# A change to a kernel

A Trainium2 kernel in raw Bass. Each change is traced through the code before it is run; then its result is given, and at the end why.

## The inputs

From the reference program:

~~~python
kernel_name = 'mk_gnn_preln_d4_gnn_r8_f9f6a8'
~~~

The reference program's inputs, by name, type and shape:

~~~text
x: float32 [12500, 32]
src: int32 [212500]
dst: int32 [212500]
edge_attr3_2x32: float32 [212500, 2, 32]
edge_attr_32: float32 [212500, 32]
edge_attr_4: float32 [212500, 4]
edge_weight: float32 [212500]
L0_gnn_attn_w: float32 [64]
L2_gnn_W1: float32 [32, 32]
L2_gnn_b1: float32 [32]
L2_gnn_W2s: float32 [32, 64]
L2_gnn_b2s: float32 [64]
L2_gnn_W2d: float32 [32, 64]
L2_gnn_b2d: float32 [64]
L2_gnn_attn: float32 [1, 2, 32]
L3_gnn_W1: float32 [32, 64]
L3_gnn_b1: float32 [64]
L3_gnn_W2: float32 [64, 256]
L3_gnn_b2: float32 [256]
L3_gnn_si_w0: float32 [8, 8]
L3_gnn_si_w1: float32 [8, 8]
~~~

## The kernel

This version passes the check below. Parts that the changes do not touch are left out, as marked.

~~~python
from contextlib import ExitStack, contextmanager
import concourse.bass as bass
from concourse import mybir
F32 = mybir.dt.float32
I32 = mybir.dt.int32
BF16 = mybir.dt.bfloat16
ALU = mybir.AluOpType
ACT = mybir.ActivationFunctionType
AX = mybir.AxisListType
P = 128
N_NODES, F = 12500, 32
N_EDGES = 212500
J = -(-N_NODES // P)
NP = P * J
C = 1664
EP = P * C
T = 52
NB = C // T
NPAIR = NB // 2
RING = 16
W0 = F + 2
HF = 2 * F
MUL = 8
MM = MUL * MUL
MLP = 64
WN = 4 * MM
KB = 13
LT = 7
LSTEPS = J // LT // 2
GT = 4
NG = T // GT
ZCH = C * HF // NB
BIG = 1e38
EPS = 1e-5
TABLES_STORED = [16, 32, 64, 80]
assert EP >= N_EDGES + P and C % T == 0 and NB % RING == 0 and C % (2 * KB) == 0 and J % (2 * LT) == 0 and T % GT == 0
EDGE_PARTS = {"src": (0, 1), "dst": (1, 2), "edge_weight": (2, 3), "edge_attr4": (3, 7), "edge_attr3": (7, 7 + HF)}
EDGE_W = 7 + HF
class Steps:
    def __init__(self, engine, semaphore):
        self.engine, self.semaphore = engine, semaphore
        self.count, self.turn = 0, 0
    def then_wait(self, instruction):
        instruction.then_inc(self.semaphore, 1)
        self.count += 1
        self.engine.wait_ge(self.semaphore, self.turn + self.count)
    @contextmanager
    def loop(self, turns, per_turn):
        start = self.count
        with self.engine.Fori(0, turns) as i:
            self.turn = i * per_turn
            yield i
            assert self.count - start == per_turn, self.count - start
        self.turn, self.count = 0, start + turns * per_turn
def bc(ap, shape, axis):
    return ap.unsqueeze(axis).to_broadcast(shape)
def flat(t):
    return t[:, :, :].rearrange("p a b -> p (a b)")
def build(nc, given, out, stop=4):
    ctx = ExitStack()
    with ctx:
        ctx.enter_context(nc.allow_non_contiguous_dma(reason="one index or scalar for each row or node"))
        def sb(name, shape, dt=F32):
            return ctx.enter_context(nc.sbuf_tensor(name, shape, dt))
        def sem(name):
            return ctx.enter_context(nc.semaphore(name))
        def dram(name, shape, dt=F32):
            return nc.dram_tensor(name, shape, dt).ap()
        tab = [dram("tab0", (NP, W0)), dram("tab1", (NP, F)), dram("tab2_src", (NP, HF)), dram("tab3", (NP, F))]
        tab2_dst = dram("tab2_dst", (NP, HF))
        sums = [dram("sums0", (EP, W0)), dram("sums1", (EP, F)), dram("sums2", (EP, F)), dram("sums3", (EP, F))]
# ... lines 72 to 80 left out
        by_node = lambda ap: ap.rearrange("(p j) w -> p j w", j=J)
        row = lambda ap: ap.rearrange("(o n) -> o n", o=1)
        x_sb = sb("x_sb", [P, J, F])
        h_sb = sb("h_sb", [P, J, F])
        h_flat = flat(h_sb)[:, 0:C]
        fetched = sb("fetched", [P, J * W0])
# ... lines 87 to 97 left out
        before = sb("before", [P, P])
        after = sb("after", [P, P])
# ... lines 100 to 107 left out
        node_idx = sb("node_idx_sb", [P, 3, J], I32)
        has_edges = sb("has_edges", [P, J])
        stat = sb("stat", [P, 4, J])
# ... lines 111 to 119 left out
        arena_n = (left() if callable(left) else left) // 4 - 16
        arena = sb("arena", [P, arena_n])
        at = [0]
        def take(n, *shape, dt=F32):
            v = arena[:, at[0]:at[0] + n]
            at[0] += n
            assert at[0] <= arena_n, (at[0], arena_n)
            v = v.bitcast(dt) if dt != F32 else v
            if len(shape) == 2:
                v = v.rearrange("p (a b) -> p a b", b=shape[1])
            if len(shape) == 3:
                v = v.rearrange("p (a b c) -> p a b c", b=shape[1], c=shape[2])
            return v
# ... lines 133 to 142 left out
        at[0] = at_sums
# ... lines 144 to 146 left out
        at[0] = 0
# ... lines 148 to 157 left out
        at[0] = at_ring
# ... lines 159 to 168 left out
        at[0] = 0
# ... lines 170 to 173 left out
        l1_carry = take(F)
        l1_zero = take(ZCH)
        at[0] = 0
# ... lines 177 to 184 left out
        l2_tabs = take(J * P, J, P)
# ... lines 186 to 188 left out
        at[0] = at_mid
# ... lines 190 to 195 left out
        at[0] = at_mid
# ... lines 197 to 201 left out
        at[0] = at_free
# ... lines 203 to 213 left out
        l3_msg = take(T * F, T, F)
        l3_sums = [take(T * F, T, F) for _ in range(2)]
        l3_carry = take(F)
        bank = [ctx.enter_context(nc.psum_tensor(f"bank{n}", [P, 2, 512], F32)) for n in range(4)]
        def layer_sems(n, single, double=""):
            d = {m: sem(f"l{n}_{m}") for m in ("rows_free sums_ready " + single).split()}
            return d | {m: [sem(f"l{n}_{m}{s}") for s in range(2)] for m in ("idx_loaded gathered stored " + double).split()}
        step = sem("dve_step")
        S = {n: sem(n) for n in """x_loaded dst_loaded attn_loaded w_loaded iota_made pool_tick var_ready std_ready x_ready
        x_updated x_stored table_ready zero_ready zero_stored diag_ready rows_ready onehot_made0 onehot_made1 onehot_used0
        onehot_used1 hist_done cnt_ready prefix_done node_idx_ready node_idx_stored node_idx_loaded
        order_known table_stored carry_done fix_fetched fix_ready fix_scattered nodes_fetched""".split()}
        SORT = {n: sem("sort_" + n) for n in """targets_ready row_ready cursor_fetched place_ready placed order_loaded
        column_ready moved0 moved1 moved2 ef_turned ef_ready stored dve_step tick""".split()}
        L0 = layer_sems(0, "target_scattered target_loaded first_fetched last_ready max_rows_ready diff_ready exp_done "
                           "scale_ready")
        L1 = layer_sems(1, "target_zeroed", "edge_loaded")
        L2 = layer_sems(2, "target_scattered row_fetched target_loaded target_used logits_ready dst_loaded diags_ready "
                           "rows_ready diff_ready exp_ready ends_ready others_ready alpha_ready inputs_ready ones_ready "
                           "msg_free", "edge_loaded logits_stored z_loaded scaled exp_done z_used")
        L2M = L2 | {"rows_free": L2["msg_free"]}
        L3 = layer_sems(3, "ones_ready", "edge_loaded mlp_loaded h_done h_taken w_done w_taken")
        LIN = {m: [sem(f"linear_{m}{s}") for s in range(2)] for m in "staged transposed t_ready done taken".split()}
        block = ctx.enter_context(nc.Block())
        def store_sums(engine, L, n, bufs, b, s):
            engine.wait_ge(L["sums_ready"], b + 1)
            engine.dma_start(by_edge(sums[n])[:, bass.ds(b * T, T), :], bufs[s]).then_inc(L["stored"][s], 16)
        def load_edges(engine, is_unsorted, to, name, part, done, free=None, count=0):
            with engine.If(is_unsorted == 0):
                rows = part(given[name])
                if free:
                    engine.wait_ge(free, count)
                engine.dma_start(to, rows).then_inc(done, 16)
            with engine.Else():
                a, b = EDGE_PARTS[name]
                rows = part(by_rank[:, a:b])
                if free:
                    engine.wait_ge(free, count)
                engine.dma_start(to.bitcast(F32), rows).then_inc(done, 16)
        def wait_moved(engine, columns):
            for n in range(3):
                engine.wait_ge(SORT[f"moved{n}"], columns * 32)
        def know_order(engine):
            engine.wait_ge(S["order_known"], 1)
            return engine.value_load(unsorted_i[0:1, 0:1], min_val=0, max_val=1)
        @block.sync
        def _(sp):
# ... lines 261 to 287 left out
            def load_idx(L, idx, b, s, turn):
                load_edges(sp, is_unsorted, idx[s], "src", lambda ap: by_edge(ap)[:, bass.ds(b * T, T), 0],
                           L["idx_loaded"][s], L["gathered"][s], turn * (16 * T))
# ... lines 291 to 302 left out
                for s in range(2):
                    load_idx(L0, l0_idx, 2 * i + s, s, i)
            def finish():
                if stop == 3:
                    for s in range(2):
                        sp.wait_ge(LIN["taken"][s], 2 * LSTEPS)
                else:
                    sp.wait_ge(S["x_updated"], min(stop, 3))
                sp.wait_ge(S["w_loaded"], 16 * 11)
                if stop > 1:
                    sp.wait_ge(L1["target_zeroed"], 16 * NB)
                sp.dma_start(by_node(out), x_sb[:, :, :]).then_inc(S["x_stored"], 16)
                sp.wait_ge(S["x_stored"], 16)
            if stop == 1:
                return finish()
            def edge_blocks(L, idx, edge, name, sums_bufs, n, more=None):
                def loads(b, s, turn):
                    load_idx(L, idx, b, s, turn)
                    load_edges(sp, is_unsorted, edge[s], name, lambda ap: by_edge(ap)[:, bass.ds(b * T, T), :],
                               L["edge_loaded"][s], L["rows_free"], b + 1)
                    if more:
                        more(b, s)
                for s in range(2):
                    loads(s, s, 0)
                with sp.Fori(1, NPAIR) as i:
                    for s in range(2):
                        loads(2 * i + s, s, i)
                        store_sums(sp, L, n, sums_bufs, 2 * i + s - 2, s)
                for s in range(2):
                    store_sums(sp, L, n, sums_bufs, NB - 2 + s, s)
            sp.wait_ge(S["x_ready"], 2)
            sp.dma_start(by_node(tab[1]), h_sb[:, :, :]).then_inc(S["table_stored"], 16)
            edge_blocks(L1, l1_idx, [w.unsqueeze(2) for w in l1_w], "edge_weight", l1_sums, 1)
            if stop == 2:
                return finish()
            for s in range(2):
                sp.wait_ge(LIN["taken"][s], LSTEPS)
            sp.dma_start(by_node(tab2_dst), l2_tabs[:, :, HF:P]).then_inc(S["table_stored"], 16)
            sp.dma_start(by_node(tab[2]), l2_tabs[:, :, 0:HF]).then_inc(S["table_stored"], 16)
            def l2_loads(b, s, turn):
                load_idx(L2, l2_idx, b, s, turn)
                load_edges(sp, is_unsorted, l2_edge[s], "edge_attr3", lambda ap: by_edge(ap)[:, bass.ds(b * T, T), :],
                           L2["edge_loaded"][s], L2["logits_stored"][s], turn * 16)
            def l2_target_load(b):
                sp.wait_ge(L2["target_used"], b)
                sp.dma_start(l2_target, by_edge(fill2)[:, bass.ds(b * T, T), :]).then_inc(L2["target_loaded"], 16)
            def l2_logits_store(b, s):
                sp.wait_ge(L2["logits_ready"], b + 1)
                sp.dma_start(by_edge(logits_dram)[:, bass.ds(b * T, T), :], l2_edge[s]).then_inc(L2["logits_stored"][s], 16)
# ... lines 352 to 369 left out
            def l2_z_load(b, s, turn):
                sp.wait_ge(L2["z_used"][s], turn)
                sp.dma_start(l2_z[s], by_edge(logits_dram)[:, bass.ds(b * T, T), :]).then_inc(L2["z_loaded"][s], 16)
# ... lines 373 to 382 left out
            def mlp_load(b, s):
                part = lambda ap: ap[:, bass.ds(b * (T * P), T * P)]
                with sp.If(is_unsorted == 0):
                    sp.dma_start(l3_ef[s], part(given["ef_t"])).then_inc(L3["mlp_loaded"][s], 16)
                with sp.Else():
                    sp.dma_start(l3_ef[s], part(by_rank_ef)).then_inc(L3["mlp_loaded"][s], 16)
            sp.wait_ge(S["x_ready"], 4)
            sp.dma_start(by_node(tab[3]), h_sb[:, :, :]).then_inc(S["table_stored"], 16)
            edge_blocks(L3, l3_idx, l3_sh, "edge_attr4", l3_sums, 3, mlp_load)
            finish()
        @block.gpsimd
        def _(pool):
# ... lines 395 to 399 left out
            def gather(to, table, idx, done):
                pool.indirect_dma_start(out=to, out_offset=None, in_=table,
                                        in_offset=bass.IndirectOffsetOnAxis(ap=idx, axis=0)).then_inc(done, 16)
            def scatter(to, rows, idx, done, last):
                pool.indirect_dma_start(out=to, out_offset=bass.IndirectOffsetOnAxis(ap=idx, axis=0), in_=rows,
                                        in_offset=None, bounds_check=last, oob_is_err=False).then_inc(done, 16)
            def tick(n, count=S["pool_tick"]):
                pool.wait_ge(count, n)
                pool.tensor_tensor(ticks[:, 0:1], ticks[:, 0:1], ticks[:, 1:2], ALU.add).then_inc(count, 1)
            def finish_layer(n, L, width):
                for s in range(2):
                    pool.wait_ge(L["stored"][s], 16 * NPAIR)
                buf = row_fix[:, 0:width]
                gather(buf, sums[n], first_end_i[:, 0:1], S["fix_fetched"])
                pool.wait_ge(S["fix_ready"], n + 1)
                scatter(sums[n], buf, first_end_i[:, 0:1], S["fix_scattered"], EP - 1)
                pool.wait_ge(S["fix_scattered"], 16 * (n + 1))
                for j in range(J):
                    gather(fetched[:, j * width:(j + 1) * width], sums[n], node_idx[:, 0, j:j + 1], S["nodes_fetched"])
            def gather_blocks(n, L, rows, idx):
                with pool.Fori(0, NPAIR) as i:
                    for s in range(2):
                        pool.wait_ge(L["idx_loaded"][s], i * 16 + 16)
                        pool.wait_ge(L["rows_free"], 2 * i + s + 1)
                        tick(2 * i + s + ticked[0])
                        for t in range(T):
                            gather(rows[s][:, t, :], tab[n], idx[s][:, t:t + 1], L["gathered"][s])
                ticked[0] += NB
# ... lines 428 to 473 left out
            finish_layer(1, L1, F)
            if stop == 2:
                return
            for s in range(2):
                pool.wait_ge(LIN["taken"][s], LSTEPS)
            for j in range(J):
                scatter(fill2, l2_tabs[:, j, HF:P], node_idx[:, 1, j:j + 1], L2["target_scattered"], EP - 1)
            pool.wait_ge(S["table_stored"], TABLES_STORED[2])
            gather(row_fix[:, 0:HF], tab2_dst, dst_first_i[:, 0:1], L2["row_fetched"])
            pool.wait_ge(L2["row_fetched"], 16)
# ... lines 484 to 501 left out
            finish_layer(3, L3, F)
        @block.scalar
        def _(act):
            def std(n):
                act.wait_ge(S["var_ready"], n + 1)
                act.activation(stat[:, 2, :], stat[:, 1, :], ACT.Sqrt).then_inc(S["std_ready"], 1)
            def linear_act(turns):
                with act.Fori(0, LSTEPS) as i:
                    for s in range(2):
                        act.wait_ge(LIN["transposed"][s], i + turns)
                        act.activation(lin_in[s], h_sb[:, bass.ds((2 * i + s) * LT, LT), :], ACT.Copy)\
                           .then_inc(LIN["staged"][s], 1)
                    for s in range(2):
                        act.wait_ge(LIN["transposed"][s], i + turns + 1)
                        act.wait_ge(LIN["done"][s], i + turns)
                        act.activation(lin_t[s][0:F, :], flat(bank[s])[0:F, 0:LT * P], ACT.Copy).then_inc(LIN["t_ready"][s], 1)
            std(0)
            act.wait_ge(S["x_ready"], 1)
            act.activation(l0_table[:, :, 0:F], h_sb[:, :, :], ACT.Copy).then_inc(S["table_ready"], 1)
            is_unsorted = know_order(act)
            act.wait_ge(S["node_idx_ready"], 1)
# ... lines 523 to 539 left out
            act.activation(l0_common[:, 2:3], l0_common[:, 1:2], ACT.Exp).then_inc(L0["exp_done"], 1)
            act.wait_ge(L0["scale_ready"], 2)
            act.activation(diag[:, 3, :], diag[:, 2, :], ACT.Exp).then_inc(L0["exp_done"], 1)
            if stop == 1:
                return
            std(1)
            act.wait_ge(S["zero_ready"], 2)
            fill2_rows = fill2.rearrange("(p k) w -> p (k w)", k=C)
            with act.Fori(0, NB) as n:
                act.dma_start(fill2_rows[:, bass.ds(n * ZCH, ZCH)], l1_zero).then_inc(L1["target_zeroed"], 16)
            if stop == 2:
                return
            std(2)
            act.wait_ge(S["x_ready"], 3)
            linear_act(0)
            act.wait_ge(L2["diff_ready"], 1)
            act.activation(l2_logit, l2_m, ACT.Exp).then_inc(L2["exp_ready"], 1)
            with act.Fori(0, NPAIR) as i:
                for s in range(2):
                    act.wait_ge(L2["scaled"][s], 2 * i + 2)
                    act.activation(l2_z[s], l2_z[s], ACT.Exp).then_inc(L2["exp_done"][s], 1)
            act.wait_ge(L2["inputs_ready"], 1)
            linear_act(LSTEPS)
            if stop == 3:
                return
            std(3)
            act.wait_ge(S["x_ready"], 4)
            linear_act(2 * LSTEPS)
            with act.Fori(0, NPAIR) as i:
                for n in range(2 * NG):
# ... lines 570 to 575 left out
        def _(pe):
# ... lines 577 to 614 left out
            def carry(L, last_sums):
                pe.wait_ge(L["rows_free"], NB + 2)
                pe.matmul(bank[3][:, 0, 0:F], from_left[:, :], last_sums, start=True, stop=True).then_inc(S["carry_done"], 1)
            def linear_pe(cols, depth, turns):
                m = cols.shape[1]
                with pe.Fori(0, LSTEPS) as i:
                    for s in range(2):
                        pe.wait_ge(LIN["staged"][s], i + turns + 1)
                        pe.wait_ge(LIN["t_ready"][s], i + turns)
                        for j in range(LT):
                            last = pe.transpose(flat(bank[s])[0:F, j * P:(j + 1) * P], lin_in[s][:, j, :], ident[:, :])
                        last.then_inc(LIN["transposed"][s], 1)
                    for s in range(2):
                        pe.wait_ge(LIN["t_ready"][s], i + turns + 1)
                        pe.wait_ge(LIN["taken"][s], i + turns)
                        for j in range(LT):
                            last = pe.matmul(flat(bank[2 + s])[:, j * m:(j + 1) * m], lin_t[s][0:depth, j * P:(j + 1) * P],
                                             cols, start=True, stop=True)
                        last.then_inc(LIN["done"][s], 1)
            carry(L1, l1_carry)
            if stop == 2:
                return
            pe.wait_ge(S["w_loaded"], 16 * 11)
            pe.wait_ge(L2["ones_ready"], 2)
            linear_pe(w_node[0:F + 1, 0:P], F + 1, 0)
            for n in range(4):
                pe.wait_ge(L2["diags_ready"], n + 1)
                pe.matmul(bank[n][:, 0, 0:P], ones[:, :], diag[:, n, :], start=True, stop=True).then_inc(L2["rows_ready"], 1)
            pe.wait_ge(L2["ends_ready"], 1)
# ... lines 644 to 654 left out
                def hidden(n):
                    q, turn = n % 2, i * NG + n // 2
                    s, g = divmod(n, NG)
                    if g == 0:
                        pe.wait_ge(L3["mlp_loaded"][s], i * 16 + 16)
                    pe.wait_ge(L3["h_taken"][q], turn)
                    pe.matmul(bank[q][0:MLP, 0, :], w_mlp1[0:F, 0:MLP], l3_ef[s][:, g * GT * P:(g + 1) * GT * P],
                              start=True, stop=True).then_inc(L3["h_done"][q], 1)
# ... lines 663 to 675 left out
        def _(v):
            dve = Steps(v, step)
            run = dve.then_wait
            def layer_norm(n):
                sq = fetched[:, 0:J * F].rearrange("p (j f) -> p j f", f=F)
                run(v.tensor_reduce(stat[:, 0, :], x_sb[:, :, :], AX.X, ALU.add))
                run(v.tensor_scalar(stat[:, 0, :], stat[:, 0, :], 1.0 / F, None, ALU.mult))
                run(v.tensor_tensor(h_sb[:, :, :], x_sb[:, :, :], bc(stat[:, 0, :], [P, J, F], 2), ALU.subtract))
                run(v.tensor_tensor(sq, h_sb[:, :, :], h_sb[:, :, :], ALU.mult))
                run(v.tensor_reduce(stat[:, 1, :], sq, AX.X, ALU.add))
                v.tensor_scalar(stat[:, 1, :], stat[:, 1, :], 1.0 / F, EPS, ALU.mult, ALU.add).then_inc(S["var_ready"], 1)
                v.wait_ge(S["std_ready"], n + 1)
                run(v.reciprocal(stat[:, 3, :], stat[:, 2, :]))
                v.scalar_tensor_tensor(h_sb[:, :, :], h_sb[:, :, :], 0.0, bc(stat[:, 3, :], [P, J, F], 2),
                                       ALU.max, ALU.mult).then_inc(S["x_ready"], 1)
                v.wait_ge(S["x_ready"], n + 1)
            def start_blocks(L, carry):
                v.memset(carry, 0.0).then_inc(L["rows_free"], 2)
            def scan_block(L, rows, to, carry, b, turn, s):
                v.wait_ge(L["stored"][s], turn * 16)
                v.wait_ge(L["rows_free"], b + 2)
                for f in range(F):
                    ins = v.tensor_tensor_scan(to[:, :, f], cont[:, bass.ds(b * T, T)], rows[:, :, f], carry[:, f:f + 1],
                                               ALU.mult, ALU.add)
                ins.then_inc(L["sums_ready"], 1)
                v.wait_ge(L["sums_ready"], b + 1)
                v.tensor_copy(carry, to[:, T - 1, :]).then_inc(L["rows_free"], 1)
            def finish_sums(n):
                v.wait_ge(S["carry_done"], n + 1)
                v.wait_ge(S["fix_fetched"], 16 * (n + 1))
                v.tensor_tensor(row_fix[:, 0:F], row_fix[:, 0:F], bank[3][:, 0, 0:F], ALU.add).then_inc(S["fix_ready"], 1)
                v.wait_ge(S["nodes_fetched"], 16 * J * (n + 1))
                y = fetched[:, 0:J * F].rearrange("p (j f) -> p j f", f=F)
                run(v.tensor_tensor(y, y, bc(has_edges[:, :], [P, J, F], 2), ALU.mult))
                return y
            def linear_add(turns):
                with v.Fori(0, LSTEPS) as i:
                    for s in range(2):
                        v.wait_ge(LIN["done"][s], i + turns + 1)
                        got = flat(bank[2 + s])[:, 0:LT * F].rearrange("p (j f) -> p j f", f=F)
                        to = x_sb[:, bass.ds((2 * i + s) * LT, LT), :]
                        v.tensor_tensor(to, to, got, ALU.add).then_inc(LIN["taken"][s], 1)
                for s in range(2):
                    v.wait_ge(LIN["taken"][s], turns + LSTEPS)
            v.memset(l0_zero, 0.0).then_inc(S["zero_ready"], 1)
            run(v.memset(ones[:, :], 1.0))
            run(v.memset(zero_b, 0.0))
# ... lines 723 to 739 left out
            v.wait_ge(S["rows_ready"], 2)
            v.tensor_scalar(unsorted_i[:, :], bank[1][:, 1, 0:1], 0.0, None, ALU.is_gt).then_inc(S["order_known"], 1)
            v.wait_ge(S["x_loaded"], 16)
            layer_norm(0)
            v.wait_ge(S["attn_loaded"], 32)
            prod = fetched[:, 0:J * F].rearrange("p (j f) -> p j f", f=F)
            run(v.tensor_tensor(prod, h_sb[:, :, :], bc(attn_bc[:, 0, 0:F], [P, J, F], 1), ALU.mult))
            run(v.tensor_reduce(l0_table[:, :, F], prod, AX.X, ALU.add))
            run(v.tensor_tensor(prod, h_sb[:, :, :], bc(attn_bc[:, 0, F:2 * F], [P, J, F], 1), ALU.mult))
# ... lines 749 to 882 left out
            v.wait_ge(S["carry_done"], 1)
            v.scalar_tensor_tensor(row_fix[:, 0:F + 1], row_fix[:, 0:F + 1], own_weight, bank[3][:, 0, 0:F + 1],
                                   ALU.mult, ALU.add).then_inc(S["fix_ready"], 1)
            v.wait_ge(S["nodes_fetched"], 16 * J)
            y = fetched[:, 0:J * W0].rearrange("p (j w) -> p j w", w=W0)
            run(v.reciprocal(stat[:, 0, :], y[:, :, F]))
            run(v.tensor_tensor(stat[:, 0, :], stat[:, 0, :], has_edges[:, :], ALU.mult))
            run(v.tensor_tensor(y[:, :, 0:F], y[:, :, 0:F], bc(stat[:, 0, :], [P, J, F], 2), ALU.mult))
            v.tensor_tensor(x_sb[:, :, :], x_sb[:, :, :], y[:, :, 0:F], ALU.add).then_inc(S["x_updated"], 1)
            v.wait_ge(S["x_updated"], 1)
            if stop == 1:
                return
            start_blocks(L1, l1_carry)
            v.memset(l1_zero, 0.0).then_inc(S["zero_ready"], 1)
            layer_norm(1)
            with dve.loop(NPAIR, 2) as i:
                for s in range(2):
                    v.wait_ge(L1["edge_loaded"][s], i * 16 + 16)
                    v.wait_ge(L1["gathered"][s], i * (16 * T) + 16 * T)
                    run(v.tensor_tensor(l1_rows[s], l1_rows[s], bc(l1_w[s], [P, T, F], 2), ALU.mult))
                    scan_block(L1, l1_rows[s], l1_sums[s], l1_carry, 2 * i + s, i, s)
            y = finish_sums(1)
            v.tensor_tensor(x_sb[:, :, :], x_sb[:, :, :], y, ALU.add).then_inc(S["x_updated"], 1)
            v.wait_ge(S["x_updated"], 2)
            if stop == 2:
                return
            v.wait_ge(L1["target_zeroed"], 16 * NB)
            for s in range(2):
                v.memset(lin_t[s][F:F + 1, :], 1.0).then_inc(L2["ones_ready"], 1)
            start_blocks(L2, l2_target_carry)
            layer_norm(2)
            with v.Fori(0, LSTEPS) as i:
                for s in range(2):
                    v.wait_ge(LIN["done"][s], i + 1)
                    got = flat(bank[2 + s])[:, 0:LT * P].rearrange("p (j f) -> p j f", f=P)
                    v.tensor_scalar(l2_tabs[:, bass.ds((2 * i + s) * LT, LT), :], got, 1.0, None, ALU.mult)\
                     .then_inc(LIN["taken"][s], 1)
            with dve.loop(NPAIR, 12) as i:
                for s in range(2):
                    b = 2 * i + s
                    rows, edge = l2_rows[s], l2_edge[s]
# ... lines 924 to 1003 left out
                    v.tensor_tensor(l2_msg, z[:, :, 0, :], z[:, :, 1, :], ALU.add).then_inc(L2["z_used"][s], 1)
                    v.wait_ge(L2["z_used"][s], i + 1)
                    scan_block(L2M, l2_msg, l2_sums[s], l2_carry, 2 * i + s, i, s)
            y = finish_sums(2)
            v.tensor_tensor(h_sb[:, :, :], h_sb[:, :, :], y, ALU.add).then_inc(L2["inputs_ready"], 1)
            linear_add(LSTEPS)
            if stop == 3:
                return
            start_blocks(L3, l3_carry)
            for q in range(2):
                v.memset(l3_h[q][MLP:MLP + 1, :], 1.0).then_inc(L3["ones_ready"], 1)
            v.wait_ge(S["w_loaded"], 16 * 11)
            v.tensor_scalar(w_node[0:F, P + F:P + 2 * F], w_node[0:F, P + F:P + 2 * F], MUL ** -0.5, None, ALU.mult)\
             .then_inc(L3["ones_ready"], 1)
            layer_norm(3)
            linear_add(2 * LSTEPS)
            with dve.loop(NPAIR, 2 * (8 + 2 * NG)) as i:
                for s in range(2):
                    rows, sh = l3_rows[s], l3_sh[s]
# ... lines 1023 to 1059 left out
                        ins = v.tensor_tensor(vec[:, :, :, m], vec[:, :, :, m], l3_red[:, 1 + m, :, :], ALU.add)
                    run(ins)
                    scan_block(L3, l3_msg, l3_sums[s], l3_carry, 2 * i + s, i, s)
            y = finish_sums(3)
            v.tensor_tensor(x_sb[:, :, :], x_sb[:, :, :], y, ALU.add).then_inc(S["x_updated"], 1)
def layout(inputs):
    import numpy as np
    def padded(name, rows, value=0):
        v = np.asarray(inputs[name])
        to = np.full((rows,) + v.shape[1:], value, v.dtype)
        to[:v.shape[0]] = v
        return to.reshape(rows, -1)
    def same(name):
        return np.ascontiguousarray(inputs[name])
    def by_output(w):
        w = w.reshape(-1, 4, MUL, MUL).transpose(0, 1, 3, 2)
        both = np.concatenate([w[:, 0], w[:, 3]], axis=2)
        return np.concatenate([v.reshape(len(w), -1) for v in (both, w[:, 1], w[:, 2])], axis=1)
    si = np.zeros((F, F), np.float32)
    si[:MUL, :MUL] = inputs["L3_gnn_si_w0"]
    for m in range(3):
        si[MUL + m::3, MUL + m::3] = inputs["L3_gnn_si_w1"]
    ef = padded("edge_attr_32", EP)
    return {
        "x": padded("x", NP),
        "src": padded("src", EP),
        "dst": padded("dst", EP, N_NODES),
        "edge_weight": padded("edge_weight", EP),
        "edge_attr4": padded("edge_attr_4", EP),
        "edge_attr3": padded("edge_attr3_2x32", EP),
        "ef": ef,
        "ef_t": np.ascontiguousarray(ef.reshape(P, C, F).transpose(2, 1, 0)).reshape(F, C * P),
        "attn0": same("L0_gnn_attn_w"),
        "attn2": same("L2_gnn_attn").reshape(HF),
        "W2s": same("L2_gnn_W2s"), "b2s": same("L2_gnn_b2s"),
        "W2d": same("L2_gnn_W2d"), "b2d": same("L2_gnn_b2d"),
        "W1": same("L2_gnn_W1"), "b1": same("L2_gnn_b1"),
        "si": si,
        "mlp_W1": same("L3_gnn_W1"), "mlp_b1": same("L3_gnn_b1"),
        "mlp_W2": np.ascontiguousarray(by_output(same("L3_gnn_W2"))),
        "mlp_b2": np.ascontiguousarray(by_output(same("L3_gnn_b2")[None])[0]),
    }
def kernel(**inputs):
    import concourse.bacc as bacc
    from concourse.bass_utils import run_bass_kernel_spmd
    arrays = layout(inputs)
    nc = bacc.Bacc("TRN2", target_bir_lowering=False, num_devices=1)
    aps = {n: nc.dram_tensor(f"in_{n}", v.shape, mybir.dt.from_np(v.dtype), kind="ExternalInput").ap()
           for n, v in arrays.items()}
    out = nc.dram_tensor("out_x", (NP, F), F32, kind="ExternalOutput").ap()
    build(nc, aps, out)
    r = run_bass_kernel_spmd(nc, [{f"in_{n}": v for n, v in arrays.items()}], core_ids=[0])
    return r.results[0]["out_x"][:N_NODES]
~~~

## The check

Each version is built for the chip and then run in the instruction-level simulator with its race detector on. The run must end, and the outputs must be finite and agree with the reference within bounds. A version can fail by a data race, a semaphore race, a deadlock, NaN or inf, wrong values, a read of memory that it has not written, or a refusal by the build. The simulator fills memory that was never written with NaN and refuses most reads of bytes that still belong to an earlier tile.

## Change 1, to the kernel above

~~~diff
--- before.py
+++ after.py
@@ -32,7 +32,9 @@
 ZCH = C * HF // NB
 BIG = 1e38
 EPS = 1e-5
-TABLES_STORED = [16, 32, 64, 80]
+CHUNK = 2 * LT
+NORMS = [0, 1, 1 + LSTEPS, 1 + 2 * LSTEPS]
+TABLES_STORED = [16, 16 * (1 + LSTEPS), 16 * (1 + 3 * LSTEPS), 16 * (1 + 4 * LSTEPS)]
 assert EP >= N_EDGES + P and C % T == 0 and NB % RING == 0 and C % (2 * KB) == 0 and J % (2 * LT) == 0 and T % GT == 0
 EDGE_PARTS = {"src": (0, 1), "dst": (1, 2), "edge_weight": (2, 3), "edge_attr4": (3, 7), "edge_attr3": (7, 7 + HF)}
 EDGE_W = 7 + HF
@@ -214,6 +216,8 @@
         l3_msg = take(T * F, T, F)
         l3_sums = [take(T * F, T, F) for _ in range(2)]
         l3_carry = take(F)
+        at[0] = arena_n - 3 * CHUNK * F
+        chunk_x, chunk_h, chunk_sq = (take(CHUNK * F, CHUNK, F) for _ in range(3))
         bank = [ctx.enter_context(nc.psum_tensor(f"bank{n}", [P, 2, 512], F32)) for n in range(4)]
         def layer_sems(n, single, double=""):
             d = {m: sem(f"l{n}_{m}") for m in ("rows_free sums_ready " + single).split()}
@@ -222,7 +226,7 @@
         S = {n: sem(n) for n in """x_loaded dst_loaded attn_loaded w_loaded iota_made pool_tick var_ready std_ready x_ready
         x_updated x_stored table_ready zero_ready zero_stored diag_ready rows_ready onehot_made0 onehot_made1 onehot_used0
         onehot_used1 hist_done cnt_ready prefix_done node_idx_ready node_idx_stored node_idx_loaded
-        order_known table_stored carry_done fix_fetched fix_ready fix_scattered nodes_fetched""".split()}
+        order_known table_stored carry_done fix_fetched fix_ready fix_scattered nodes_fetched0 nodes_fetched1""".split()}
         SORT = {n: sem("sort_" + n) for n in """targets_ready row_ready cursor_fetched place_ready placed order_loaded
         column_ready moved0 moved1 moved2 ef_turned ef_ready stored dve_step tick""".split()}
         L0 = layer_sems(0, "target_scattered target_loaded first_fetched last_ready max_rows_ready diff_ready exp_done "
@@ -303,16 +307,22 @@
                 for s in range(2):
                     load_idx(L0, l0_idx, 2 * i + s, s, i)
             def finish():
-                if stop == 3:
-                    for s in range(2):
-                        sp.wait_ge(LIN["taken"][s], 2 * LSTEPS)
-                else:
-                    sp.wait_ge(S["x_updated"], min(stop, 3))
                 sp.wait_ge(S["w_loaded"], 16 * 11)
                 if stop > 1:
                     sp.wait_ge(L1["target_zeroed"], 16 * NB)
-                sp.dma_start(by_node(out), x_sb[:, :, :]).then_inc(S["x_stored"], 16)
-                sp.wait_ge(S["x_stored"], 16)
+                if stop < 4:
+                    sp.wait_ge(S["x_ready"], NORMS[stop] + LSTEPS)
+                with sp.Fori(0, LSTEPS) as i:
+                    chunk = bass.ds(i * CHUNK, CHUNK)
+                    if stop == 4:
+                        sp.wait_ge(S["x_updated"], 3 * LSTEPS + 1 + i)
+                    sp.dma_start(by_node(out)[:, chunk, :], x_sb[:, chunk, :]).then_inc(S["x_stored"], 16)
+                sp.wait_ge(S["x_stored"], 16 * LSTEPS)
+            def store_table(n):
+                with sp.Fori(0, LSTEPS) as i:
+                    chunk = bass.ds(i * CHUNK, CHUNK)
+                    sp.wait_ge(S["x_ready"], NORMS[n] + 1 + i)
+                    sp.dma_start(by_node(tab[n])[:, chunk, :], h_sb[:, chunk, :]).then_inc(S["table_stored"], 16)
             if stop == 1:
                 return finish()
             def edge_blocks(L, idx, edge, name, sums_bufs, n, more=None):
@@ -330,15 +340,16 @@
                         store_sums(sp, L, n, sums_bufs, 2 * i + s - 2, s)
                 for s in range(2):
                     store_sums(sp, L, n, sums_bufs, NB - 2 + s, s)
-            sp.wait_ge(S["x_ready"], 2)
-            sp.dma_start(by_node(tab[1]), h_sb[:, :, :]).then_inc(S["table_stored"], 16)
+            store_table(1)
             edge_blocks(L1, l1_idx, [w.unsqueeze(2) for w in l1_w], "edge_weight", l1_sums, 1)
             if stop == 2:
                 return finish()
-            for s in range(2):
-                sp.wait_ge(LIN["taken"][s], LSTEPS)
-            sp.dma_start(by_node(tab2_dst), l2_tabs[:, :, HF:P]).then_inc(S["table_stored"], 16)
-            sp.dma_start(by_node(tab[2]), l2_tabs[:, :, 0:HF]).then_inc(S["table_stored"], 16)
+            with sp.Fori(0, LSTEPS) as i:
+                chunk = bass.ds(i * CHUNK, CHUNK)
+                for s in range(2):
+                    sp.wait_ge(LIN["taken"][s], i + 1)
+                sp.dma_start(by_node(tab[2])[:, chunk, :], l2_tabs[:, chunk, 0:HF]).then_inc(S["table_stored"], 16)
+                sp.dma_start(by_node(tab2_dst)[:, chunk, :], l2_tabs[:, chunk, HF:P]).then_inc(S["table_stored"], 16)
             def l2_loads(b, s, turn):
                 load_idx(L2, l2_idx, b, s, turn)
                 load_edges(sp, is_unsorted, l2_edge[s], "edge_attr3", lambda ap: by_edge(ap)[:, bass.ds(b * T, T), :],
@@ -386,8 +397,7 @@
                     sp.dma_start(l3_ef[s], part(given["ef_t"])).then_inc(L3["mlp_loaded"][s], 16)
                 with sp.Else():
                     sp.dma_start(l3_ef[s], part(by_rank_ef)).then_inc(L3["mlp_loaded"][s], 16)
-            sp.wait_ge(S["x_ready"], 4)
-            sp.dma_start(by_node(tab[3]), h_sb[:, :, :]).then_inc(S["table_stored"], 16)
+            store_table(3)
             edge_blocks(L3, l3_idx, l3_sh, "edge_attr4", l3_sums, 3, mlp_load)
             finish()
         @block.gpsimd
@@ -415,7 +425,10 @@
                 scatter(sums[n], buf, first_end_i[:, 0:1], S["fix_scattered"], EP - 1)
                 pool.wait_ge(S["fix_scattered"], 16 * (n + 1))
                 for j in range(J):
-                    gather(fetched[:, j * width:(j + 1) * width], sums[n], node_idx[:, 0, j:j + 1], S["nodes_fetched"])
+                    i, s = j // CHUNK, j // LT % 2
+                    if i and j % LT == 0:
+                        pool.wait_ge(S[f"nodes_fetched{s}"], 16 * LT * (n * LSTEPS + i))
+                    gather(fetched[:, j * width:(j + 1) * width], sums[n], node_idx[:, 0, j:j + 1], S[f"nodes_fetched{s}"])
             def gather_blocks(n, L, rows, idx):
                 with pool.Fori(0, NPAIR) as i:
                     for s in range(2):
@@ -474,9 +487,9 @@
             finish_layer(1, L1, F)
             if stop == 2:
                 return
-            for s in range(2):
-                pool.wait_ge(LIN["taken"][s], LSTEPS)
             for j in range(J):
+                if j % LT == 0:
+                    pool.wait_ge(LIN["taken"][j // LT % 2], j // CHUNK + 1)
                 scatter(fill2, l2_tabs[:, j, HF:P], node_idx[:, 1, j:j + 1], L2["target_scattered"], EP - 1)
             pool.wait_ge(S["table_stored"], TABLES_STORED[2])
             gather(row_fix[:, 0:HF], tab2_dst, dst_first_i[:, 0:1], L2["row_fetched"])
@@ -502,11 +515,12 @@
             finish_layer(3, L3, F)
         @block.scalar
         def _(act):
-            def std(n):
-                act.wait_ge(S["var_ready"], n + 1)
-                act.activation(stat[:, 2, :], stat[:, 1, :], ACT.Sqrt).then_inc(S["std_ready"], 1)
-            def linear_act(turns):
+            def std(n, i=0, count=CHUNK):
+                act.wait_ge(S["var_ready"], NORMS[n] + 1 + i)
+                act.activation(stat[:, 2, 0:count], stat[:, 1, 0:count], ACT.Sqrt).then_inc(S["std_ready"], 1)
+            def linear_act(turns, first=lambda i: None, then=lambda i: None):
                 with act.Fori(0, LSTEPS) as i:
+                    first(i)
                     for s in range(2):
                         act.wait_ge(LIN["transposed"][s], i + turns)
                         act.activation(lin_in[s], h_sb[:, bass.ds((2 * i + s) * LT, LT), :], ACT.Copy)\
@@ -515,7 +529,8 @@
                         act.wait_ge(LIN["transposed"][s], i + turns + 1)
                         act.wait_ge(LIN["done"][s], i + turns)
                         act.activation(lin_t[s][0:F, :], flat(bank[s])[0:F, 0:LT * P], ACT.Copy).then_inc(LIN["t_ready"][s], 1)
-            std(0)
+                    then(i)
+            std(0, 0, J)
             act.wait_ge(S["x_ready"], 1)
             act.activation(l0_table[:, :, 0:F], h_sb[:, :, :], ACT.Copy).then_inc(S["table_ready"], 1)
             is_unsorted = know_order(act)
@@ -540,30 +555,30 @@
             act.activation(l0_common[:, 2:3], l0_common[:, 1:2], ACT.Exp).then_inc(L0["exp_done"], 1)
             act.wait_ge(L0["scale_ready"], 2)
             act.activation(diag[:, 3, :], diag[:, 2, :], ACT.Exp).then_inc(L0["exp_done"], 1)
+            with act.Fori(0, LSTEPS) as i:
+                std(1, i)
             if stop == 1:
                 return
-            std(1)
             act.wait_ge(S["zero_ready"], 2)
             fill2_rows = fill2.rearrange("(p k) w -> p (k w)", k=C)
             with act.Fori(0, NB) as n:
                 act.dma_start(fill2_rows[:, bass.ds(n * ZCH, ZCH)], l1_zero).then_inc(L1["target_zeroed"], 16)
+            def normed(i):
+                std(2, i)
+                act.wait_ge(S["x_ready"], NORMS[2] + 1 + i)
+            linear_act(0, normed)
             if stop == 2:
                 return
-            std(2)
-            act.wait_ge(S["x_ready"], 3)
-            linear_act(0)
             act.wait_ge(L2["diff_ready"], 1)
             act.activation(l2_logit, l2_m, ACT.Exp).then_inc(L2["exp_ready"], 1)
             with act.Fori(0, NPAIR) as i:
                 for s in range(2):
                     act.wait_ge(L2["scaled"][s], 2 * i + 2)
                     act.activation(l2_z[s], l2_z[s], ACT.Exp).then_inc(L2["exp_done"][s], 1)
-            act.wait_ge(L2["inputs_ready"], 1)
-            linear_act(LSTEPS)
+            linear_act(LSTEPS, lambda i: act.wait_ge(L2["inputs_ready"], i + 1), lambda i: std(3, i))
             if stop == 3:
                 return
-            std(3)
-            act.wait_ge(S["x_ready"], 4)
+            act.wait_ge(S["x_ready"], NORMS[3] + LSTEPS)
             linear_act(2 * LSTEPS)
             with act.Fori(0, NPAIR) as i:
                 for n in range(2 * NG):
@@ -632,11 +647,11 @@
                                              cols, start=True, stop=True)
                         last.then_inc(LIN["done"][s], 1)
             carry(L1, l1_carry)
-            if stop == 2:
-                return
             pe.wait_ge(S["w_loaded"], 16 * 11)
             pe.wait_ge(L2["ones_ready"], 2)
             linear_pe(w_node[0:F + 1, 0:P], F + 1, 0)
+            if stop == 2:
+                return
             for n in range(4):
                 pe.wait_ge(L2["diags_ready"], n + 1)
                 pe.matmul(bank[n][:, 0, 0:P], ones[:, :], diag[:, n, :], start=True, stop=True).then_inc(L2["rows_ready"], 1)
@@ -676,19 +691,25 @@
         def _(v):
             dve = Steps(v, step)
             run = dve.then_wait
-            def layer_norm(n):
-                sq = fetched[:, 0:J * F].rearrange("p (j f) -> p j f", f=F)
-                run(v.tensor_reduce(stat[:, 0, :], x_sb[:, :, :], AX.X, ALU.add))
-                run(v.tensor_scalar(stat[:, 0, :], stat[:, 0, :], 1.0 / F, None, ALU.mult))
-                run(v.tensor_tensor(h_sb[:, :, :], x_sb[:, :, :], bc(stat[:, 0, :], [P, J, F], 2), ALU.subtract))
-                run(v.tensor_tensor(sq, h_sb[:, :, :], h_sb[:, :, :], ALU.mult))
-                run(v.tensor_reduce(stat[:, 1, :], sq, AX.X, ALU.add))
-                v.tensor_scalar(stat[:, 1, :], stat[:, 1, :], 1.0 / F, EPS, ALU.mult, ALU.add).then_inc(S["var_ready"], 1)
-                v.wait_ge(S["std_ready"], n + 1)
-                run(v.reciprocal(stat[:, 3, :], stat[:, 2, :]))
-                v.scalar_tensor_tensor(h_sb[:, :, :], h_sb[:, :, :], 0.0, bc(stat[:, 3, :], [P, J, F], 2),
-                                       ALU.max, ALU.mult).then_inc(S["x_ready"], 1)
-                v.wait_ge(S["x_ready"], n + 1)
+            def layer_norm(n, i, x, centred, sq, h):
+                count = x.shape[1]
+                mean, var, std, scale = (stat[:, k, 0:count] for k in range(4))
+                run(v.tensor_reduce(mean, x, AX.X, ALU.add))
+                run(v.tensor_scalar(mean, mean, 1.0 / F, None, ALU.mult))
+                run(v.tensor_tensor(centred, x, bc(mean, [P, count, F], 2), ALU.subtract))
+                run(v.tensor_tensor(sq, centred, centred, ALU.mult))
+                run(v.tensor_reduce(var, sq, AX.X, ALU.add))
+                v.tensor_scalar(var, var, 1.0 / F, EPS, ALU.mult, ALU.add).then_inc(S["var_ready"], 1)
+                v.wait_ge(S["std_ready"], NORMS[n] + 1 + i)
+                run(v.reciprocal(scale, std))
+                v.scalar_tensor_tensor(h, centred, 0.0, bc(scale, [P, count, F], 2), ALU.max, ALU.mult)\
+                 .then_inc(S["x_ready"], 1)
+                v.wait_ge(S["x_ready"], NORMS[n] + 1 + i)
+            def norm_chunk(n, i):
+                js = bass.ds(i * CHUNK, CHUNK)
+                v.tensor_scalar(x_sb[:, js, :], chunk_x, 1.0, None, ALU.mult).then_inc(S["x_updated"], 1)
+                layer_norm(n, i, chunk_x, chunk_h, chunk_sq, h_sb[:, js, :])
+                v.wait_ge(S["x_updated"], NORMS[n] + i)
             def start_blocks(L, carry):
                 v.memset(carry, 0.0).then_inc(L["rows_free"], 2)
             def scan_block(L, rows, to, carry, b, turn, s):
@@ -700,23 +721,26 @@
                 ins.then_inc(L["sums_ready"], 1)
                 v.wait_ge(L["sums_ready"], b + 1)
                 v.tensor_copy(carry, to[:, T - 1, :]).then_inc(L["rows_free"], 1)
-            def finish_sums(n):
+            def fix_sums(n):
                 v.wait_ge(S["carry_done"], n + 1)
                 v.wait_ge(S["fix_fetched"], 16 * (n + 1))
                 v.tensor_tensor(row_fix[:, 0:F], row_fix[:, 0:F], bank[3][:, 0, 0:F], ALU.add).then_inc(S["fix_ready"], 1)
-                v.wait_ge(S["nodes_fetched"], 16 * J * (n + 1))
-                y = fetched[:, 0:J * F].rearrange("p (j f) -> p j f", f=F)
-                run(v.tensor_tensor(y, y, bc(has_edges[:, :], [P, J, F], 2), ALU.mult))
-                return y
-            def linear_add(turns):
-                with v.Fori(0, LSTEPS) as i:
-                    for s in range(2):
-                        v.wait_ge(LIN["done"][s], i + turns + 1)
-                        got = flat(bank[2 + s])[:, 0:LT * F].rearrange("p (j f) -> p j f", f=F)
-                        to = x_sb[:, bass.ds((2 * i + s) * LT, LT), :]
-                        v.tensor_tensor(to, to, got, ALU.add).then_inc(LIN["taken"][s], 1)
-                for s in range(2):
-                    v.wait_ge(LIN["taken"][s], turns + LSTEPS)
+                v.wait_ge(S["fix_scattered"], 16 * (n + 1))
+            def node_sums(n, i, width=F):
+                js = bass.ds(i * CHUNK, CHUNK)
+                y = fetched[:, 0:J * width].rearrange("p (j w) -> p j w", w=width)[:, js, 0:F]
+                for s in range(2):
+                    v.wait_ge(S[f"nodes_fetched{s}"], i * (16 * LT) + 16 * LT * (n * LSTEPS + 1))
+                if n:
+                    run(v.tensor_tensor(y, y, bc(has_edges[:, js], [P, CHUNK, F], 2), ALU.mult))
+                return y, js
+            def linear_add(turns, i, to_chunk=None):
+                for s in range(2):
+                    v.wait_ge(LIN["done"][s], i + turns + 1)
+                    got = flat(bank[2 + s])[:, 0:LT * F].rearrange("p (j f) -> p j f", f=F)
+                    x = x_sb[:, bass.ds((2 * i + s) * LT, LT), :]
+                    to = to_chunk[:, s * LT:(s + 1) * LT, :] if to_chunk is not None else x
+                    v.tensor_tensor(to, x, got, ALU.add).then_inc(LIN["taken"][s], 1)
             v.memset(l0_zero, 0.0).then_inc(S["zero_ready"], 1)
             run(v.memset(ones[:, :], 1.0))
             run(v.memset(zero_b, 0.0))
@@ -740,9 +764,9 @@
             v.wait_ge(S["rows_ready"], 2)
             v.tensor_scalar(unsorted_i[:, :], bank[1][:, 1, 0:1], 0.0, None, ALU.is_gt).then_inc(S["order_known"], 1)
             v.wait_ge(S["x_loaded"], 16)
-            layer_norm(0)
+            prod = fetched[:, 0:J * F].rearrange("p (j f) -> p j f", f=F)
+            layer_norm(0, 0, x_sb[:, :, :], h_sb[:, :, :], prod, h_sb[:, :, :])
             v.wait_ge(S["attn_loaded"], 32)
-            prod = fetched[:, 0:J * F].rearrange("p (j f) -> p j f", f=F)
             run(v.tensor_tensor(prod, h_sb[:, :, :], bc(attn_bc[:, 0, 0:F], [P, J, F], 1), ALU.mult))
             run(v.tensor_reduce(l0_table[:, :, F], prod, AX.X, ALU.add))
             run(v.tensor_tensor(prod, h_sb[:, :, :], bc(attn_bc[:, 0, F:2 * F], [P, J, F], 1), ALU.mult))
@@ -883,40 +907,42 @@
             v.wait_ge(S["carry_done"], 1)
             v.scalar_tensor_tensor(row_fix[:, 0:F + 1], row_fix[:, 0:F + 1], own_weight, bank[3][:, 0, 0:F + 1],
                                    ALU.mult, ALU.add).then_inc(S["fix_ready"], 1)
-            v.wait_ge(S["nodes_fetched"], 16 * J)
-            y = fetched[:, 0:J * W0].rearrange("p (j w) -> p j w", w=W0)
-            run(v.reciprocal(stat[:, 0, :], y[:, :, F]))
-            run(v.tensor_tensor(stat[:, 0, :], stat[:, 0, :], has_edges[:, :], ALU.mult))
-            run(v.tensor_tensor(y[:, :, 0:F], y[:, :, 0:F], bc(stat[:, 0, :], [P, J, F], 2), ALU.mult))
-            v.tensor_tensor(x_sb[:, :, :], x_sb[:, :, :], y[:, :, 0:F], ALU.add).then_inc(S["x_updated"], 1)
-            v.wait_ge(S["x_updated"], 1)
+            v.wait_ge(S["fix_scattered"], 16)
+            start_blocks(L1, l1_carry)
+            v.memset(l1_zero, 0.0).then_inc(S["zero_ready"], 1)
+            with dve.loop(LSTEPS, 10) as i:
+                weight = stat[:, 0, 0:CHUNK]
+                y, js = node_sums(0, i, W0)
+                denominator = fetched[:, 0:J * W0].rearrange("p (j w) -> p j w", w=W0)[:, js, F]
+                run(v.reciprocal(weight, denominator))
+                run(v.tensor_tensor(weight, weight, has_edges[:, js], ALU.mult))
+                run(v.tensor_tensor(y, y, bc(weight, [P, CHUNK, F], 2), ALU.mult))
+                run(v.tensor_tensor(chunk_x, x_sb[:, js, :], y, ALU.add))
+                norm_chunk(1, i)
             if stop == 1:
                 return
-            start_blocks(L1, l1_carry)
-            v.memset(l1_zero, 0.0).then_inc(S["zero_ready"], 1)
-            layer_norm(1)
             with dve.loop(NPAIR, 2) as i:
                 for s in range(2):
                     v.wait_ge(L1["edge_loaded"][s], i * 16 + 16)
                     v.wait_ge(L1["gathered"][s], i * (16 * T) + 16 * T)
                     run(v.tensor_tensor(l1_rows[s], l1_rows[s], bc(l1_w[s], [P, T, F], 2), ALU.mult))
                     scan_block(L1, l1_rows[s], l1_sums[s], l1_carry, 2 * i + s, i, s)
-            y = finish_sums(1)
-            v.tensor_tensor(x_sb[:, :, :], x_sb[:, :, :], y, ALU.add).then_inc(S["x_updated"], 1)
-            v.wait_ge(S["x_updated"], 2)
-            if stop == 2:
-                return
+            fix_sums(1)
             v.wait_ge(L1["target_zeroed"], 16 * NB)
             for s in range(2):
                 v.memset(lin_t[s][F:F + 1, :], 1.0).then_inc(L2["ones_ready"], 1)
             start_blocks(L2, l2_target_carry)
-            layer_norm(2)
-            with v.Fori(0, LSTEPS) as i:
+            with dve.loop(LSTEPS, 8) as i:
+                y, js = node_sums(1, i)
+                run(v.tensor_tensor(chunk_x, x_sb[:, js, :], y, ALU.add))
+                norm_chunk(2, i)
                 for s in range(2):
                     v.wait_ge(LIN["done"][s], i + 1)
                     got = flat(bank[2 + s])[:, 0:LT * P].rearrange("p (j f) -> p j f", f=P)
                     v.tensor_scalar(l2_tabs[:, bass.ds((2 * i + s) * LT, LT), :], got, 1.0, None, ALU.mult)\
                      .then_inc(LIN["taken"][s], 1)
+            if stop == 2:
+                return
             with dve.loop(NPAIR, 12) as i:
                 for s in range(2):
                     b = 2 * i + s
@@ -1004,9 +1030,14 @@
                     v.tensor_tensor(l2_msg, z[:, :, 0, :], z[:, :, 1, :], ALU.add).then_inc(L2["z_used"][s], 1)
                     v.wait_ge(L2["z_used"][s], i + 1)
                     scan_block(L2M, l2_msg, l2_sums[s], l2_carry, 2 * i + s, i, s)
-            y = finish_sums(2)
-            v.tensor_tensor(h_sb[:, :, :], h_sb[:, :, :], y, ALU.add).then_inc(L2["inputs_ready"], 1)
-            linear_add(LSTEPS)
+            fix_sums(2)
+            with dve.loop(LSTEPS, 7) as i:
+                y, js = node_sums(2, i)
+                v.tensor_tensor(h_sb[:, js, :], h_sb[:, js, :], y, ALU.add).then_inc(L2["inputs_ready"], 1)
+                linear_add(LSTEPS, i, chunk_x)
+                for s in range(2):
+                    v.wait_ge(LIN["taken"][s], i + LSTEPS + 1)
+                norm_chunk(3, i)
             if stop == 3:
                 return
             start_blocks(L3, l3_carry)
@@ -1015,8 +1046,10 @@
             v.wait_ge(S["w_loaded"], 16 * 11)
             v.tensor_scalar(w_node[0:F, P + F:P + 2 * F], w_node[0:F, P + F:P + 2 * F], MUL ** -0.5, None, ALU.mult)\
              .then_inc(L3["ones_ready"], 1)
-            layer_norm(3)
-            linear_add(2 * LSTEPS)
+            with v.Fori(0, LSTEPS) as i:
+                linear_add(2 * LSTEPS, i)
+            for s in range(2):
+                v.wait_ge(LIN["taken"][s], 3 * LSTEPS)
             with dve.loop(NPAIR, 2 * (8 + 2 * NG)) as i:
                 for s in range(2):
                     rows, sh = l3_rows[s], l3_sh[s]
@@ -1060,8 +1093,10 @@
                         ins = v.tensor_tensor(vec[:, :, :, m], vec[:, :, :, m], l3_red[:, 1 + m, :, :], ALU.add)
                     run(ins)
                     scan_block(L3, l3_msg, l3_sums[s], l3_carry, 2 * i + s, i, s)
-            y = finish_sums(3)
-            v.tensor_tensor(x_sb[:, :, :], x_sb[:, :, :], y, ALU.add).then_inc(S["x_updated"], 1)
+            fix_sums(3)
+            with dve.loop(LSTEPS, 1) as i:
+                y, js = node_sums(3, i)
+                v.tensor_tensor(x_sb[:, js, :], x_sb[:, js, :], y, ALU.add).then_inc(S["x_updated"], 1)
 def layout(inputs):
     import numpy as np
     def padded(name, rows, value=0):
~~~

### Trace

1. The diff, in order.
- Constants: J = 98, LT = 7, LSTEPS = 7, CHUNK = 14, NORMS = [0, 1, 8, 15], TABLES_STORED = [16, 128, 352, 464].
- `chunk_x`, `chunk_h`, `chunk_sq`: 448 floats each, in the last 1344 floats of the arena.
- `nodes_fetched` is split into two semaphores.
- sync: `finish`, `store_table` and the tab2 stores go by chunks of 14 columns.
- gpsimd: node gathers are gated by group of 7; the fill2 scatters are gated on `taken`.
- scalar: `std(n, i, count)`; `linear_act` gets hooks; std(1..3) run per chunk.
- tensor: only a `stop == 2` return moves.
- vector: `layer_norm`, `norm_chunk`, `fix_sums`, `node_sums`, `linear_add`; start_blocks(L1) and the l1_zero memset move earlier; the L3 start moves after norm 3.

2. Step counts against the asserts in `Steps.loop`. `layer_norm` has six `run` calls (reduce, scale, subtract, square, reduce, reciprocal). Layer 0 to 1: reciprocal, two multiplies, add, plus 6 = 10, as in `dve.loop(LSTEPS, 10)`; `node_sums(0, ...)` runs none. Layer 1 to 2: 1 + 1 + 6 = 8. Layer 2 to 3: 1 + 6 = 7. Last: 1. All agree.

3. `x_ready`: 1 after norm 0, then 2..8, 9..15, 16..22. Waits are `NORMS[n] + 1 + i`: 2+i, 9+i, 16+i. ACT's wait before linear_act(2*LSTEPS) is 15+7 = 22. `var_ready` and `std_ready` have the same counts; ACT's `std(0, 0, J)` gives 1. `x_updated`: norm_chunk gives 1..7, 8..14, 15..21, and its wait `NORMS[n] + i` is 1+i, 8+i, 15+i. The last loop gives 22..28 and the output waits for 22+i. They agree on trips 0, 3 and 6.

4. `table_stored`: 16, then 7 stores give 128, 14 give 352, 7 give 464. Can a wait be met by a mixture of stores? 352 is the full total issued up to that point, and the next stores need x_ready 16, far behind the L2 gathers. 128 is likewise a full total. `x_stored` is awaited only at 112, all seven. No partial total is used.

5. Node gathers. Per s and layer there are 49 gathers, 784 counts. DVE waits for `i * 112 + 112 * (7n + 1)`: n=0, i=0 is 112; i=3 is 448; i=6 is 784; n=1, i=0 is 896. Can early increments of group i+1 fill the count for group i? The Trainium skill's DMA page warns of exactly that for DMAs in flight on one semaphore. Pool's `pool.wait_ge(S[f"nodes_fetched{s}"], 16 * LT * (n * LSTEPS + i))` lets group i start only when the i earlier groups of the layer are complete. For i = 0, Pool has waited for `fix_ready` n+1, issued by DVE after its last wait of the previous layer. Closed by those waits.

6. `fetched` itself: DVE multiplies chunk i in place while Pool writes later columns. Chunk 2 at width 34 is floats 952..1427, and group 4 ends there; the column ranges are disjoint. The next layer's gathers wait on `fix_ready`, behind all DVE reads. `sq` no longer uses `fetched` after norm 0.

7. The arena and the earlier start. `start_blocks(L1, l1_carry)` and the l1_zero memset now run before the node gathers finish. Do they overwrite L0 buffers still being stored? Pool waits `L["stored"][s]` to 16*NPAIR before the fix gather, and DVE now has `v.wait_ge(S["fix_scattered"], 16)`. L0 sums are in DRAM by then, and carry_done covers PE's read. `row_fix` was read by that scatter, which is also complete. The later layers have the same wait in `fix_sums`.

8. Chunk buffers at the end of the arena. Norm 1: L1 loads start after store_table(1), so after x_ready 8. Norm 2: L1 stores are complete (fix_scattered) and target_zeroed is awaited. The live L2 items are l2_tabs (12544 floats from the low part), l2_target_carry and lin_in/lin_t; their exact offsets are in left-out lines, with nothing printed that puts them at the end. L2 loads start after all `taken`. Norm 3: L2 stores are complete, and L3 loads follow x_ready 22. That last x_ready increment comes behind the chunk_x copy on the same engine; the Trainium skill says VectorE's queue is strict FIFO, and the copy is many waited instructions earlier.

9. norm_chunk on one engine. chunk_x is written by a `run` add, or by linear_add followed by waits on both `taken` to i+8. Copy and reduce only read it. At the chunk's end `x_updated` is awaited before chunk_x is rewritten. chunk_h's last read carries x_ready, also awaited. `stat[:, 2]` is rewritten by ACT only after the next var_ready, behind the waited reciprocal. `weight` in stat[:, 0] is consumed by a `run` multiply before mean takes the row.

10. h_sb. Norm 2 overwrites chunks that store_table(1) read: Pool's L1 gathers come behind the table stores by the unchanged scheme, and DVE has waited for them. Norm 3 overwrites chunk i that ACT staged: staged, transposed, t_ready, done and taken form the chain DVE waits on. `inputs_ready` i+1 covers the addition that ACT reads. The tab3 and L3 staging reads meet no later write.

11. Deadlock in layer 2? ACT trip i: std(2, i), x_ready 9+i, stage, copy lin_t. DVE trip i: chunk norm, then done i+1. PE trip i: transposes after staged, matmuls after t_ready and taken i. On trip 0 taken 0 passes; on trip 6 PE needs taken 6, given in trip 5. In layer 3, ACT's `then` hook std(3, i) follows t_ready; DVE needs done i+8, then raises var_ready 16+i, which ACT is at. No cycle. ACT's std(1) loop needs only DVE chunks, and DVE does not wait on target_zeroed until after L1.

12. PSUM. DVE reads bank[3] in fix_sums(1). PE's linear_pe writes bank[3] only after lin_t is ready, which needs DVE's later x_ready. Between trips `taken` protects bank[2+s] and `t_ready` bank[s]. PE's carry for L2 comes after the last taken through rows_free. No two engines share a bank unordered.

13. fill2 scatters: j = 0 waits taken[0] >= 1, j = 7 taken[1] >= 1, j = 91 taken[1] >= 7; j // 14 + 1 is right in each. Column j is written by step (2i+s)*7, the same mapping. Zeroing is ordered by DVE's target_zeroed wait before the first taken. The swapped tab2/tab2_dst stores are awaited together at 352. `row_fix` is refilled after that, past the DVE and scatter uses.

14. The L3 start after norm 3: could PE wait on L3 `ones_ready` before the linear that norm 3 needs? In the earlier order these increments also followed linear_add(LSTEPS), so such a wait would already have blocked. linear_add(14 + i) and the wait for 21 match 7 × 3. Edge loads still wait for rows_free. The final output chunk i is read after x_updated 22+i, and no later write touches it.

15. Legality: tensor_scalar and tensor_tensor on fp32 views, in SBUF but for the one PSUM input of `linear_add`, dynamic `bass.ds` slices as already used on x_sb; shapes match, [P,14,32] for the chunks and [P,7,32] in `linear_add`. `int + i` expressions in waits are simple affine values. Numerics per node are unchanged.

16. No fault was found. The riskiest new accesses are the end-of-arena chunks, closed by the fix_scattered and x_ready waits, and the per-group node gathers, closed by Pool's gate. Residual doubt lies in left-out offsets. The forecast is that the version passes.

Verdict before the run: it passes the check (chance of passing: 86 in 100).

### Result

The version passed the check.

## Why change 1 passed

A near version failed with a semaphore race:

~~~text
SemaphoreRace: DVE (I-10454) waits for semaphore $133 nodes_fetched >= 224, which can be met by Pool (I-4121) (incremented it to 16), Pool (I-4124) (incremented it to 32), Pool (I-4127) (incremented it to 48), Pool (I-4130) (incremented it to 64), Pool (I-4133) (incremented it to 80), Pool (I-4136) (incremented it to 96), Pool (I-4139) (incremented it to 112), Pool (I-4142) (incremented it to 128), Pool (I-4145) (incremented it to 144), Pool (I-4148) (incremented it to 160), Pool (I-4151) (incremented it to 176), Pool (I-4154) (incremented it to 192), Pool (I-4157) (incremented it to 208), Pool (I-4160) (incremented it to 224) and also by Pool (I-4163) (incremented it to 240), Pool (I-4166)  [cut]
~~~

From that version to this one (the hunks that bear on the fault; 12 others are left out):

~~~diff
--- before.py
+++ after.py
@@ -225,5 +227,5 @@
         x_updated x_stored table_ready zero_ready zero_stored diag_ready rows_ready onehot_made0 onehot_made1 onehot_used0
         onehot_used1 hist_done cnt_ready prefix_done node_idx_ready node_idx_stored node_idx_loaded
-        order_known table_stored carry_done fix_fetched fix_ready fix_scattered nodes_fetched""".split()}
+        order_known table_stored carry_done fix_fetched fix_ready fix_scattered nodes_fetched0 nodes_fetched1""".split()}
         SORT = {n: sem("sort_" + n) for n in """targets_ready row_ready cursor_fetched place_ready placed order_loaded
         column_ready moved0 moved1 moved2 ef_turned ef_ready stored dve_step tick""".split()}
@@ -424,5 +426,8 @@
                 pool.wait_ge(S["fix_scattered"], 16 * (n + 1))
                 for j in range(J):
-                    gather(fetched[:, j * width:(j + 1) * width], sums[n], node_idx[:, 0, j:j + 1], S["nodes_fetched"])
+                    i, s = j // CHUNK, j // LT % 2
+                    if i and j % LT == 0:
+                        pool.wait_ge(S[f"nodes_fetched{s}"], 16 * LT * (n * LSTEPS + i))
+                    gather(fetched[:, j * width:(j + 1) * width], sums[n], node_idx[:, 0, j:j + 1], S[f"nodes_fetched{s}"])
             def gather_blocks(n, L, rows, idx):
                 with pool.Fori(0, NPAIR) as i:
@@ -720,14 +730,16 @@
                 js = bass.ds(i * CHUNK, CHUNK)
                 y = fetched[:, 0:J * width].rearrange("p (j w) -> p j w", w=width)[:, js, 0:F]
-                v.wait_ge(S["nodes_fetched"], 16 * J * n + 16 * CHUNK + i * (16 * CHUNK))
+                for s in range(2):
+                    v.wait_ge(S[f"nodes_fetched{s}"], i * (16 * LT) + 16 * LT * (n * LSTEPS + 1))
                 if n:
                     run(v.tensor_tensor(y, y, bc(has_edges[:, js], [P, CHUNK, F], 2), ALU.mult))
                 return y, js
-            def linear_add(turns, i):
+            def linear_add(turns, i, to_chunk=None):
                 for s in range(2):
                     v.wait_ge(LIN["done"][s], i + turns + 1)
                     got = flat(bank[2 + s])[:, 0:LT * F].rearrange("p (j f) -> p j f", f=F)
-                    to = x_sb[:, bass.ds((2 * i + s) * LT, LT), :]
-                    v.tensor_tensor(to, to, got, ALU.add).then_inc(LIN["taken"][s], 1)
+                    x = x_sb[:, bass.ds((2 * i + s) * LT, LT), :]
+                    to = to_chunk[:, s * LT:(s + 1) * LT, :] if to_chunk is not None else x
+                    v.tensor_tensor(to, x, got, ALU.add).then_inc(LIN["taken"][s], 1)
             v.memset(l0_zero, 0.0).then_inc(S["zero_ready"], 1)
             run(v.memset(ones[:, :], 1.0))
~~~

The weak place is DVE consuming `fetched` by chunks while Pool is still gathering later columns.

In the near version all 98 gathers of a layer increment one `nodes_fetched`, and Pool never waits between them. DVE's first wait is 16 * CHUNK = 224. The message says the first 14 gathers can meet it, I-4121 to I-4160, but so can I-4163 and later ones. A count of 224 therefore does not prove that the first 14 columns landed.

The message shows only that later gathers can meet the wait. The Trainium skill's DMA page gives the rule behind it: a DMA's engines finish independently and each adds its own increment, so a later DMA in flight can fill the count of an earlier one.

This version gives alternate groups of LT = 7 columns their own semaphore. Pool runs `pool.wait_ge(S[f"nodes_fetched{s}"], 16 * LT * (n * LSTEPS + i))` before group i > 0 of each parity. DVE waits for 112 * (7n + 1 + i) on both semaphores. The next group of that parity is issued only once that exact total has arrived, so no later increment can meet the wait. Group 0 of the next layer follows Pool's wait on `fix_ready`, which DVE raises after its last wait of the layer before.

The other differences, such as `chunk_x`, are not tied to this message.

The trace in hindsight. Step 5 decided it: it asked whether group i+1 could fill group i's count, closed that with Pool's gate and closed group 0 with `fix_ready`. That is the near version's fault, and the recount agrees: 112, 448, 784, 896.

A statement in step 6 is false. It says "group 4 ends there" of float 1427. Group 4 is columns 28 to 34 and ends at float 1189; group 5 ends at 1427. The disjointness it supports still holds.

Step 8 rests on unseen arena offsets, and step 12 on unseen users of the banks after the L2 linear. The pass settles both for the simulator only; the chip was not run.

To carry over. When one bulk wait on many DMAs is split into waits for partial totals, check that the increment of every DMA beyond each total on that semaphore is ordered after the increments which that total counts, or after the wait, across trips and across the boundary to the next layer.
